# A change to a kernel

A Trainium2 kernel in raw Bass. Each change is traced through the code before it is run; then its result is given, and at the end why.

## The inputs

From the reference program:

~~~python
kernel_name = 'mk_prb_d2_jaxref_r8_b1c2cc'
~~~

The reference program's inputs, by name, type and shape:

~~~text
L0_attn_x: float32 [8, 256, 256]
L0_attn_W: float32 [256, 256]
L0_attn_lam_logit: float32 [4]
L0_attn_eta: float32 [4]
L0_attn_gamma: float32 [256]
L0_attn_beta: float32 [256]
L0_ffn_Wg: float32 [8, 256, 256]
L0_ffn_Wu: float32 [8, 256, 256]
L0_ffn_Wd: float32 [8, 256, 256]
L0_ffn_Ga: float32 [2, 256, 64]
L0_ffn_Gb: float32 [2, 64, 256]
L0_ffn_Ua: float32 [2, 256, 64]
L0_ffn_Ub: float32 [2, 64, 256]
L0_ffn_Da: float32 [2, 256, 64]
L0_ffn_Db: float32 [2, 64, 256]
L0_ffn_Wr: float32 [256, 8]
L0_ffn_temperature: float32 [1]
L1_attn_Wr: float32 [256, 256]
L1_attn_Wk: float32 [256, 256]
L1_attn_Wv: float32 [256, 256]
L1_attn_Wo: float32 [256, 256]
L1_attn_decay: float32 [256]
L1_attn_gn_weight: float32 [256]
L1_attn_gn_bias: float32 [256]
L1_ffn_gate_w: float32 [8, 256]
L1_ffn_expert_w: float32 [8, 256, 256]
L1_ffn_expert_b: float32 [8, 256]
~~~

## The kernel

This version passes the check below. Parts that the changes do not touch are left out, as marked.

~~~python
import math
from contextlib import ExitStack
import numpy as np
import concourse.bass as bass
from concourse import mybir
from concourse.alu_op_type import AluOpType as ALU
F32 = mybir.dt.float32
F32R = mybir.dt.float32r
I32 = mybir.dt.int32
U32 = mybir.dt.uint32
ACT = mybir.ActivationFunctionType
AX = mybir.AxisListType
P = 128
BATCH, TIME, D = 8, 256, 256
E = 8
RANK = 64
LORA = 6
KC = D // P
GB = 2
GT = GB * TIME
TILES = GT // P
# ... lines 22 to 28 stand in the diff
BIAS_ROWS = (0, 32, 64)
BIAS_K = 96
# ... lines 31 to 35 left out
ORDER = (2, 3, 4, 5, 6, 7, 0, 1)
NAMES = [f"gate{ORDER[0]}", f"up{ORDER[0]}"]
for _s in range(1, E):
# ... lines 39 to 45 stand in the diff
HALVES = (slice(0, TILES // 2), slice(TILES // 2, TILES))
LORA_NAMES = ("gate0", "up0", "gate1", "up1", "down0", "down1")
CHUNKS = ((0, 1), (1, 2), (2, 4), (4, 5), (5, 8), (8, 10), (10, 13), (13, 17), (17, 21), (21, 25), (25, 28),
# ... lines 49 to 57 stand in the diff
    def __init__(self, eng, sem):
        self.eng, self.sem, self.count = eng, sem, 0
# ... lines 60 to 63 left out
def build(nc, x, weights, lora_gu, lora_down, small, bias, gamma_row, beta_row, out):
    ctx = ExitStack()
    with ctx:
# ... lines 67 to 70 left out
        w_hi = sb("w_hi", [P, MATS, KC, D], F32R)
        w_lo_at = nc.sbuf_base
        w_lo = sb("w_lo", [P, MATS, KC, D], F32R)
# ... lines 74 to 78 left out
        beta = sb("beta", [P, D])
        carry_gain = sb("carry_gain", [P, KC, TIME])
# ... lines 81 to 85 left out
        decay, norm_w, norm_b = channel[:, 0, :], channel[:, 1, :], channel[:, 2, :]
# ... lines 87 to 93 left out
        ln = sb("ln", [P, TILES, D])
# ... lines 95 to 98 left out
        yT_hi = nc.alloc_sbuf_tensor_at("yT_hi", [P, KC, GT], F32R, offset=y_at)
        yT_lo = nc.alloc_sbuf_tensor_at("yT_lo", [P, KC, GT], F32R, offset=y_at + KC * GT * 4)
# ... lines 101 to 106 left out
        mid = sb("mid", [P, KC, GT])
        mid_hi = sb("mid_hi", [P, 2, KC, GT], F32R)
        mid_lo = sb("mid_lo", [P, 2, KC, GT], F32R)
# ... lines 110 to 115 stand in the diff
        mv0 = sb("mv0", [P, TILES, 2])
        rstd0 = sb("rstd0", [P, TILES])
# ... lines 118 to 125 left out
        stats_g = sb("stats_g", [P, GB, KC * 6])
# ... lines 127 to 153 left out
        G0, U0, G1, U1, D0, D1, M0, M1 = [
            ctx.enter_context(nc.psum_tensor(n, [P, 512], F32))
            for n in ("G0", "U0", "G1", "U1", "D0", "D1", "M0", "M1")]
        GU = [G0, U0, G1, U1]
        DN = [D0, D1]
        MT = [M0, M1]
# ... lines 160 to 169 left out
        xn_act_ready = sem("xn_act_ready")
        beta_loaded = sem("beta_loaded")
# ... lines 172 to 177 left out
        stored = sem("stored")
# ... lines 179 to 192 left out
        chain_back = sem("chain_back")
# ... lines 194 to 201 left out
        beta_added = sem("beta_added")
# ... lines 203 to 210 left out
        mid_ready = sem("mid_ready")
        mid_hi_ready = sem("mid_hi_ready")
        mid_lo_ready = sem("mid_lo_ready")
        down_ps = sem("down_ps")
        down_added = sem("down_added")
        yn_ready = sem("yn_ready")
# ... lines 217 to 219 left out
        logit1_ps = sem("logit1_ps")
# ... lines 221 to 226 left out
        rkv_ps = sem("rkv_ps")
        r_ready = sem("r_ready")
        att_out = sem("att_out")
# ... lines 230 to 233 left out
        att_hi_ready = sem("att_hi_ready")
        att_lo_ready = sem("att_lo_ready")
# ... lines 236 to 239 left out
        half_gu_ps = sem("half_gu_ps")
        half_silu_ready = sem("half_silu_ready")
        half_mid_ready = sem("half_mid_ready")
        half_mid_hi_ready = sem("half_mid_hi_ready")
        half_mid_lo_ready = sem("half_mid_lo_ready")
        half_down_ps = sem("half_down_ps")
        half_down_added = sem("half_down_added")
        def at(g, per, n):
            return g * per + n
        def w_at(tile, name, k, cols=slice(0, D)):
            return tile[:, WHERE[name], k, cols]
        def load_x(eng, g, half):
            rows = x[bass.ds(g * GT + half * 2 * P, 2 * P), :]
            eng.dma_start(xres[:, 2 * half:2 * half + 2, :], rows.rearrange("(t p) d -> p t d", p=P))\
# ... lines 254 to 259 stand in the diff
        @block.sync
        def _(sp):
            def load_chunk(c):
                first, end = CHUNKS[c]
                sp.dma_start(w_raw[:, first:end, :], weights[:, first:end, :]).then_inc(chunk_loaded[c], 16)
            def load_gu(e):
                rows = slice(e * RANK, (e + 1) * RANK)
                sp.dma_start(gu_factors[rows, :, :], lora_gu[rows, :, :]).then_inc(lora_gu_loaded[e], 16)
# ... lines 268 to 278 stand in the diff
            for row in BIAS_ROWS:
                sp.dma_start(bias_raw[row:row + E, :], bias[:, :]).then_inc(bias_loaded, 16)
            for c in range(7, len(CHUNKS)):
                load_chunk(c)
            sp.wait_ge(toep_made, 1)
            sp.dma_start(gamma[:, :], gamma_row[:, :].partition_broadcast(P)).then_inc(gamma_loaded, 16)
# ... lines 285 to 292 left out
        def _(pool):
# ... lines 294 to 304 left out
            def add_beta(g):
                pool.wait_ge(xn_ready, at(g, 2, 2))
                pool.wait_ge(xn_act_ready, at(g, 2, 2))
                for t in range(TILES):
                    last = nc.gpsimd.tensor_tensor(xres[:, t, :], xres[:, t, :], beta[:, :], ALU.add)
                last.then_inc(beta_added, 1)
            def split_low(first, end):
                for n in range(first, end):
                    pool.wait_ge(high_ready, n + 1)
                    flat = w_lo[:, n, :, :].rearrange("p k d -> p (k d)")
# ... lines 315 to 322 stand in the diff
            pool.wait_ge(mid_ready, at(0, 2 * E, 2 * 1 + 2))
# ... lines 324 to 333 stand in the diff
            row = BIAS_ROWS[1]
            nc.gpsimd.tensor_tensor(bias_w[row:row + E, :], bias_raw[row:row + E, :],
                                    bias_w[row:row + E, :].bitcast(F32), ALU.subtract).then_inc(bias_made, 1)
            pool.wait_ge(bias_made, 3)
            nc.gpsimd.memset(mean_w, 1.0 / P).then_inc(bias_made, 1)
            def scan_add(g):
# ... lines 340 to 344 left out
                pool.wait_ge(down_added, at(g, 2 * E, 2 * (SCAN_AT[g] + (g > 0)) + 2))
                for t in range(TILES):
                    pool.wait_ge(scan_scaled, at(g, TILES, t + 1))
                    nc.gpsimd.tensor_tensor(acc[:, t, :], acc[:, t, :], scan_part[:, t, :], ALU.add)\
                        .then_inc(scan_added, 1)
# ... lines 350 to 364 stand in the diff
                    split_low(36, MATS)
                att_low(g)
        @block.tensor
        def _(pe):
            def need(name):
                n = WHERE[name]
                if n in VECTOR_LOW:
                    pe.wait_ge(vector_low_ready, VECTOR_LOW.index(n) + 1)
                else:
                    pe.wait_ge(pool_low_ready, POOL_LOW.index(n) + 1)
            def passes(out_ap, pairs, first=True, last=True):
                n = 0
                for a_hi, a_lo, b_hi, b_lo in pairs:
                    for a, b in ((a_hi, b_hi), (a_hi, b_lo), (a_lo, b_hi)):
                        ins = nc.tensor.matmul(out_ap, a, b, start=(first and n == 0),
                                               stop=(last and n == 3 * len(pairs) - 1))
                        n += 1
                return ins
# ... lines 383 to 389 left out
            def transpose_x(g):
                for k in range(KC):
                    for t in range(TILES):
                        if k == 0:
                            if t < 2:
                                pe.wait_ge(xn_ready, at(g, 2, t + 1))
                            else:
                                pe.wait_ge(xn_act_ready, at(g, 2, t - 1))
# ... lines 398 to 412 stand in the diff
                    for half in range(2):
                        cols = slice((2 * b + half) * P, (2 * b + half + 1) * P)
                        ins = passes(MT[b][:, half * D:(half + 1) * D],
                                     [(xT_hi[:, k, cols], xT_lo[:, k, cols], w_at(w_hi, "mix", k),
                                       w_at(w_lo, "mix", k)) for k in range(KC)])
                    ins.then_inc(z_ps, 1)
            def scan(g):
                pe.wait_ge(z_lo_ready, at(g, GB, GB))
                now = (toep_hi[:, 0:P], toep_lo[:, 0:P])
                before = (toep_hi[:, P:TIME], toep_lo[:, P:TIME])
# ... lines 423 to 453 left out
            def down(g, e):
                need(f"down{ORDER[e]}")
                pe.wait_ge(mid_lo_ready, at(g, 2 * E, 2 * e + 2))
                for t in range(TILES):
                    if t % 2 == 0 and e:
                        pe.wait_ge(down_added, at(g, 2 * E, 2 * (e - 1) + t // 2 + 1))
                    cols = slice(t * P, (t + 1) * P)
                    ins = passes(DN[t // 2][:, (t % 2) * D:(t % 2 + 1) * D],
                                 [(mid_hi[:, e % 2, k, cols], mid_lo[:, e % 2, k, cols],
# ... lines 463 to 494 stand in the diff
                    for k in range(KC):
                        ins = nc.tensor.transpose(MT[k][:, t * P:(t + 1) * P], ln[:, t, k * P:(k + 1) * P],
# ... lines 497 to 505 stand in the diff
                    if c == 0:
                        need(name)
                    passes(bank[:, cols], [(w_at(w_hi, name, k, slice(c * P, (c + 1) * P)),
                                            w_at(w_lo, name, k, slice(c * P, (c + 1) * P)),
                                            yT_hi[:, k, cols], yT_lo[:, k, cols]) for k in range(KC)])\
                        .then_inc(rkv_ps, 1)
            def expert_pair(g, job):
# ... lines 513 to 516 left out
                bank = (GU + MT)[job % 6]
# ... lines 518 to 540 left out
            def project_o(g):
# ... lines 542 to 545 left out
                for t in range(TILES):
                    cols = slice(t * P, (t + 1) * P)
# ... lines 548 to 559 left out
            gate_up(0, 0, [1])
# ... lines 561 to 567 stand in the diff
                    if g == 0 and e == 2:
# ... lines 569 to 592 left out
                if nxt is not None:
# ... lines 594 to 604 left out
                    pe.wait_ge(mid_ready, at(nxt, 2 * E, 2))
                    pe.wait_ge(logit0_ready, at(nxt, 1, 1))
                    pe.wait_ge(down_added, at(g, 2 * E, 2 * E))
# ... lines 608 to 638 stand in the diff
                        transpose_gates(g)
# ... lines 640 to 649 left out
        def _(act):
            def copy(o, i):
# ... lines 652 to 658 stand in the diff
                else:
                    act.wait_ge(chunk_loaded[CHUNK_OF[n]], 16)
                copy(w_hi[:, n, :, :].rearrange("p k d -> p (k d)"), w_raw[:, n, :]).then_inc(high_ready, 1)
            def x_high(g):
                for k in range(KC):
                    act.wait_ge(xT_ps, at(g, KC, k + 1))
                    copy(xT_hi[:, k, :], MT[k][:, :]).then_inc(xT_hi_ready, 1)
            def z_high(g):
                for b in range(GB):
                    act.wait_ge(z_ps, at(g, GB, b + 1))
                    copy(z_hi[:, :, b, :], halves_of(MT[b])).then_inc(z_hi_ready, 1)
            def silu(g, e, c, mid_used=True):
                act.wait_ge(gu_ps, at(g, 4 * E, 4 * e + 2 * c + 1))
                if mid_used:
                    act.wait_ge(mid_lo_ready, at(g, 2 * E, 2 * (e - 1) + c + 1 if e else 0))
                nc.scalar.activation(mid[:, c, :], GU[2 * c][:, :], ACT.Silu).then_inc(silu_ready, 1)
            def mid_high(g, e, c):
# ... lines 676 to 691 stand in the diff
                nc.scalar.activation(th0[:, :, :], logit0[:, :, :], ACT.Tanh, scale=0.5).then_inc(route_act, 1)
# ... lines 693 to 698 left out
            def scan_norm(g):
                act.wait_ge(scan_stats_ready, at(g, 1, 1))
                for t in range(TILES):
                    nc.scalar.activation(scan_part[:, t, :], MT[t % 2][:, (t // 2) * D:(t // 2 + 1) * D],
                                         ACT.Identity, scale=rstd_h[:, t:t + 1], bias=shift_h[:, t:t + 1])\
                        .then_inc(scan_normed, 1)
# ... lines 705 to 711 left out
            nc.scalar.activation(lam[:, 0, :], lam[:, 0, :], ACT.Tanh, scale=0.5).then_inc(lam_tanh, 1)
            nc.scalar.activation(decay, decay, ACT.Tanh, scale=0.5).then_inc(decay_tanh, 1)
# ... lines 714 to 716 left out
            high(2)
            x_high(0)
# ... lines 719 to 729 stand in the diff
            silu(0, 1, 1)
            for c in range(KC):
                mid_high(0, 1, c)
# ... lines 733 to 739 stand in the diff
                    silu(g, e, 1)
# ... lines 741 to 746 left out
                    if split_weights:
                        for n in range(HIGH_BY[e - 1], HIGH_BY[e]):
                            high(n)
                    if e == 2 and nxt is not None:
# ... lines 751 to 779 stand in the diff
                    act.wait_ge(gap_ready, at(g, 1, 1))
                    nc.scalar.activation(th1[:, :], gap[:, :], ACT.Tanh, scale=0.5).then_inc(th1_ready, 1)
                if nxt is not None:
                    tanh_r(0, at(nxt, 2 * E, 1))
                    tanh_gap()
# ... lines 785 to 805 stand in the diff
        def _(dve):
# ... lines 807 to 810 left out
            back = Chain(dve, chain_back)
# ... lines 812 to 929 left out
            def mid_mul(g, e, chunks=range(KC)):
                for c in chunks:
                    dve.wait_ge(silu_ready, at(g, 2 * E, 2 * e + c + 1))
                    dve.wait_ge(gu_ps, at(g, 4 * E, 4 * e + 2 * c + 2))
                    v.tensor_tensor(mid[:, c, :], mid[:, c, :], GU[2 * c + 1][:, :], ALU.mult)\
                        .then_inc(mid_ready, 1)
            def mid_low(g, e, chunks=range(KC)):
                for c in chunks:
# ... lines 938 to 944 stand in the diff
                        dve.wait_ge(down_ps, at(g, 2 * E, 2 * e + t // 2 + 1))
                    ins = v.scalar_tensor_tensor(acc[:, t, :], DN[t // 2][:, (t % 2) * D:(t % 2 + 1) * D],
                                                 weight0[:, t, ORDER[e]:ORDER[e] + 1],
                                                 (acc if e else xres)[:, t, :],
                                                 ALU.mult, ALU.add)
# ... lines 950 to 983 stand in the diff
                for t in (2 * h, 2 * h + 1):
                    ins = v.bn_stats(stats1[:, t, :], acc[:, t, :])
                return ins
            def y_norm(g, last_stats, tiles=WHOLE):
                norm_end(back, last_stats, stats1, mv1, rstd1, tiles)
                for t in range(tiles.start, tiles.stop):
                    v.tensor_scalar(ln[:, t, :], acc[:, t, :], mv1[:, t, 0:1], rstd1[:, t:t + 1],
                                    ALU.subtract, ALU.mult).then_inc(yn_ready, 1)
            def y_low(g, part=0, tiles=WHOLE):
                cols = slice(tiles.start * P, tiles.stop * P)
                for k in range(KC):
                    dve.wait_ge(yT_hi_ready, at(g, KC, KC * part + k + 1))
                    low(yT_lo[:, k, cols], MT[k][:, cols], yT_hi[:, k, cols]).then_inc(yT_lo_ready, 1)
            def gates_start(g):
                dve.wait_ge(logit1_ps, at(g, 1, 1))
                back(v.tensor_copy(halves[:, :, :, :].rearrange("p t a e -> p (t a e)"), M1[:, 0:TILES * 2 * E]))
                v.tensor_tensor(logit1[:, :, :], halves[:, :, 0, :], halves[:, :, 1, :], ALU.add)\
                    .then_inc(logit1_read, 1)
                dve.wait_ge(logit1_read, at(g, 1, 1))
                top_two(back, logit1)
                v.tensor_tensor(gap[:, :], top_v[:, :, 0], top_v[:, :, 1], ALU.subtract).then_inc(gap_ready, 1)
            def gates_end(g):
                dve.wait_ge(th1_ready, at(g, 1, 1))
                v.tensor_scalar(top_w[:, :, 0], th1[:, :], 0.5, 0.5, ALU.mult, ALU.add)
                back(v.tensor_scalar(top_w[:, :, 1], th1[:, :], -0.5, 0.5, ALU.mult, ALU.add))
                back(v.tensor_tensor(picked[:, :, :, :], picked[:, :, :, :],
                                     top_w[:, :, :].unsqueeze(3).broadcast_to([P, TILES, 2, E]), ALU.mult))
                back(v.tensor_tensor(gates[:, :, :], picked[:, :, 0, :], picked[:, :, 1, :], ALU.add))
            def spread_gates(g):
                back(v.memset(gates_wide, 0.0))
                parts = gates_wide.rearrange("p t (n c) -> p t n c", n=len(BIAS_ROWS))[:, :, :, 0:E]
                for n in range(3):
                    ins = v.tensor_copy(parts[:, :, n, :].bitcast(F32R), gates[:, :, :])
# ... lines 1017 to 1027 stand in the diff
                    ins = v.tensor_tensor_scan(att[:, c, b, :], decay[:, c:c + 1].broadcast_to([P, TIME]),
                                               att[:, c, b, :], 0.0, ALU.mult, ALU.add)
                back(ins)
                dve.wait_ge(r_ready, at(g, KC, c + 1))
                v.scalar_tensor_tensor(ln[:, 2 * c:2 * c + 2, :].rearrange("p b t -> p (b t)"), mid[:, c, :], 1.0,
                                       ln[:, 2 * c:2 * c + 2, :].rearrange("p b t -> p (b t)"),
                                       ALU.add, ALU.mult).then_inc(att_out, 1)
# ... lines 1035 to 1090 left out
            def make_carry_gain(c):
                if c == 0:
                    dve.wait_ge(toep_made, 1)
                    dve.wait_ge(decay_tanh, 1)
                    setup(v.tensor_scalar(decay, decay, 0.5, 0.5, ALU.mult, ALU.add))
                    setup(v.tensor_scalar(decay, decay, 1e-7, None, ALU.max))
                p = carry_gain[:, c, :]
                d = decay[:, c:c + 1].broadcast_to([P, TIME - 1])
                setup(v.memset(p[:, 0:1], 1.0))
                setup(v.tensor_tensor_scan(p[:, 1:TIME], d, d, 1.0, ALU.mult, ALU.min))
                setup(v.tensor_scalar(p, p, 1e10, 1.0, ALU.mult, ALU.min))
            def split_routers():
                dve.wait_ge(small_loaded, 16)
                setup(v.reciprocal(inv_temp[:, :], temp))
                hi, lo = [routers[:, :, :, part, :].rearrange("p n k e -> p (n k) e") for part in range(2)]
# ... lines 1106 to 1112 left out
            def vector_low(n):
                dve.wait_ge(high_ready, n + 1)
                low(w_lo[:, n, :, :].rearrange("p k d -> p (k d)"), w_raw[:, n, :],
                    w_hi[:, n, :, :].rearrange("p k d -> p (k d)")).then_inc(vector_low_ready, 1)
            v.memset(xT_lo[:, 0, :].bitcast(F32), 0.0).then_inc(warm_made, 1)
            split_routers()
            x_norm(0, x_stats(0))
# ... lines 1120 to 1127 stand in the diff
            route_middle(0)
# ... lines 1129 to 1143 stand in the diff
                        mid_mul(g, e, [1])
                    mid_low(g, e)
# ... lines 1146 to 1151 left out
                    down_add(g, e - 1)
                    if e == NORM_AT[g] and nxt is not None:
# ... lines 1154 to 1188 stand in the diff
                    mid_mul(nxt, 0, [0])
                    y_low(g)
                    route_start(nxt)
# ... lines 1192 to 1208 stand in the diff
                    pair_add(g, job)
                    if job == 3:
# ... lines 1211 to 1237 left out
    router = np.stack([a(L0_ffn_Wr).reshape(KC, P, E), a(L1_ffn_gate_w).T.reshape(KC, P, E)]).transpose(2, 0, 1, 3)
# ... lines 1239 to 1262 left out
~~~

## The check

Each version is built for the chip and then run in the instruction-level simulator with its race detector on. The run must end, and the outputs must be finite and agree with the reference within bounds. A version can fail by a data race, a semaphore race, a deadlock, NaN or inf, wrong values, a read of memory that it has not written, or a refusal by the build. The simulator fills memory that was never written with NaN and refuses most reads of bytes that still belong to an earlier tile. The race detector takes semaphore waits and drains, with what follows from them, as order. Queue order serves between TensorE's matmuls and transposes, except in the row-tile case below; on another engine it does not order a compute instruction's write after an earlier compute instruction's read, whatever the distance. It also counts as data races, when nothing orders them, two engines on one PSUM bank and 32-partition quadrant, reads included; two matmuls from different row tiles of one tiling mode into one bank and quadrant; and two Pool instructions in which different Q7 cores both read or both write the same 16 partitions, the cores being counted from each operand's start partition. A wait on an engine's compute instruction covers its earlier compute instructions. Most reads of SBUF or PSUM bytes last written under another tensor's name are refused, padding included.

## Change 1, to the kernel above

~~~diff
--- before.py
+++ after.py
@@ -22,7 +22,10 @@
 GROUPS = BATCH // GB
 SCAN_AT = (5, 3, 3, 3)
 NORM_AT = (4, 5, 5, 5)
-UNITS = {(6, 0): 0, (7, 0): 1, (6, 1): 2, (7, 1): 3}
+SKEWED = (5, 6, 7)
+UNIT = {(e, h): len(SKEWED) * h + i for h in range(2) for i, e in enumerate(SKEWED)}
+UNIT_BANK = (0, 0, 0, 1, 0, 1)
+UNITS = len(UNIT)
 SCANS = 4
 PAIRS = E // 2
 JOBS = PAIRS * TILES
@@ -39,7 +42,7 @@
     NAMES += [f"gate{ORDER[_s]}", f"up{ORDER[_s]}", f"down{ORDER[_s - 1]}"]
     if _s == SCAN_AT[0]:
         NAMES += ["mix"]
-NAMES += [f"down{ORDER[E - 1]}", "r", "k", "v"] + [f"expert{_e}" for _e in range(E)] + ["o"]
+NAMES = NAMES[:-1] + ["r", "k", "v"] + NAMES[-1:] + [f"down{ORDER[E - 1]}"] + [f"expert{_e}" for _e in range(E)] + ["o"]
 WHERE = {name: n for n, name in enumerate(NAMES)}
 MATS = len(NAMES)
 WHOLE = slice(0, TILES)
@@ -49,9 +52,10 @@
           (28, 32), (32, 36), (36, 37))
 CHUNK_OF = {n: c for c, (first, end) in enumerate(CHUNKS) for n in range(first, end)}
 assert sorted(CHUNK_OF) == list(range(MATS))
-HIGH_BY = (7, 10, 14, 19, 23, 30, 34, MATS)
-VECTOR_LOW = (0, 1, 28, 29, 32, 33)
+HIGH_BY = (7, 10, 16, 21, 26, 32, 35, MATS)
+VECTOR_LOW = (0, 1)
 POOL_LOW = tuple(n for n in range(MATS) if n not in VECTOR_LOW)
+FIRST_BETA = 3
 WARMUPS = 20
 SMALL = 2 * KC * E + 2 * SCANS + 1 + 3 * KC
 class Chain:
@@ -110,6 +114,7 @@
         acc = sb("acc", [P, TILES, D])
         att_hi, att_lo = mid_hi[:, 1, :, :], mid_lo[:, 1, :, :]
         att = ln[:, :, :].rearrange("p (c b) t -> p c b t", c=KC)
+        att_late = ln[:, :, :].rearrange("p (b c) t -> p c b t", c=KC)
         gates_wide = mid[:, 1, 0:TILES * BIAS_K].rearrange("p (t c) -> p t c", t=TILES)
         gatesT = nc.alloc_sbuf_tensor_at("gatesT", [BIAS_K, GT], F32R, offset=mid_at)
         stats0 = sb("stats0", [P, TILES, 6])
@@ -254,6 +259,10 @@
                 .then_inc(x_loaded[half], 16)
         def half_cols(h):
             return slice(h * TIME, (h + 1) * TIME)
+        def per_batch(a):
+            return a.rearrange("p (b t) -> p b t", b=GB)
+        def att_of(g):
+            return att if g < GROUPS - 1 else att_late
         def halves_of(bank):
             return bank[:, :].rearrange("p (n d) -> p n d", n=2)
         block = ctx.enter_context(nc.Block())
@@ -268,11 +277,11 @@
             sp.sem_inc(stored, 16 * TILES)
             sp.sem_inc(result_ready, TILES)
             load_x(sp, 0, 0)
-            for c in range(5):
+            for c in range(6):
                 load_chunk(c)
+            sp.dma_start(beta[:, :], beta_row[:, :].partition_broadcast(P)).then_inc(beta_loaded, 16)
             load_gu(0)
-            for c in range(5, 7):
-                load_chunk(c)
+            load_chunk(6)
             load_gu(1)
             sp.dma_start(down_factors[:, :, :], lora_down[:, :, :]).then_inc(lora_down_loaded, 16)
             sp.wait_ge(bias_made, 1)
@@ -315,8 +324,7 @@
                     nc.gpsimd.tensor_tensor(flat, w_raw[:, n, :],
                                             w_hi[:, n, :, :].rearrange("p k d -> p (k d)").bitcast(F32),
                                             ALU.subtract).then_inc(pool_low_ready, 1)
-            pool.wait_ge(beta_loaded, 16)
-            add_beta(0)
+            pool.wait_ge(xn_act_ready, 2)
             split_low(2, 4)
             pool.wait_ge(toep_made, 1)
             split_low(4, 7)
@@ -324,10 +332,14 @@
             split_low(7, 8)
             pool.wait_ge(routed, 1)
             split_low(8, 14)
-            pool.wait_ge(mid_ready, at(0, 2 * E, 2 * 4 + 1))
-            split_low(14, 17)
+            pool.wait_ge(beta_loaded, 16)
+            pool.wait_ge(down_added, at(0, 2 * E, 2 * FIRST_BETA))
+            for t in range(TILES):
+                ins = nc.gpsimd.tensor_tensor(acc[:, t, :], acc[:, t, :], beta[:, :], ALU.add)
+            ins.then_inc(beta_added, 1)
+            split_low(14, 20)
             pool.wait_ge(xn_ready, at(1, 2, 2))
-            split_low(17, 28)
+            split_low(20, 32)
             pool.wait_ge(bias_loaded, 16 * 3)
             nc.gpsimd.tensor_copy(bias_w[:, :], bias_raw[0:BIAS_K, :]).then_inc(bias_made, 1)
             pool.wait_ge(bias_made, 2)
@@ -350,15 +362,16 @@
             def att_low(g):
                 for c in range(KC):
                     pool.wait_ge(att_hi_ready, at(g, KC, c + 1))
-                    nc.gpsimd.tensor_tensor(att_lo[:, c, :], ln[:, 2 * c:2 * c + 2, :].rearrange("p b t -> p (b t)"),
-                                            att_hi[:, c, :].bitcast(F32), ALU.subtract).then_inc(att_lo_ready, 1)
+                    nc.gpsimd.tensor_tensor(per_batch(att_lo[:, c, :]), att_of(g)[:, c, :, :],
+                                            per_batch(att_hi[:, c, :]).bitcast(F32), ALU.subtract)\
+                        .then_inc(att_lo_ready, 1)
             for g in range(GROUPS):
                 scan_add(g)
                 if 0 < g < GROUPS - 1:
                     add_beta(g + 1)
                 if g == 0:
                     pool.wait_ge(yn_ready, TILES)
-                    split_low(30, 32)
+                    split_low(32, 34)
                     pool.wait_ge(gain_ready, 1)
                     split_low(34, 36)
                     add_beta(1)
@@ -398,15 +411,14 @@
                         ins = nc.tensor.transpose(MT[k][:, t * P:(t + 1) * P], ln[:, t, k * P:(k + 1) * P],
                                                   ident[:, :])
                     ins.then_inc(xT_ps, 1)
-            def router(bank, layer, hi, lo, done, tiles=WHOLE):
-                for t in range(tiles.start, tiles.stop):
+            def router(bank, layer, hi, lo, done):
+                for t in range(TILES):
                     cols = slice(t * P, (t + 1) * P)
                     for n, (part, k) in enumerate([(part, k) for part in (hi, lo) for k in range(KC)]):
                         ins = nc.tensor.matmul(bank[:, t * 2 * E:(t + 1) * 2 * E], part[:, k, cols],
                                                routers[:, layer, k, :, :].rearrange("p a e -> p (a e)"),
                                                start=n == 0, stop=n == 2 * KC - 1)
-                if tiles.stop == TILES:
-                    ins.then_inc(done, 1)
+                ins.then_inc(done, 1)
             def scan_input(g):
                 need("mix")
                 for b in range(GB):
@@ -463,32 +475,47 @@
                                    w_at(w_hi, f"down{ORDER[e]}", k), w_at(w_lo, f"down{ORDER[e]}", k)) for k in range(KC)])
                     if t % 2:
                         ins.then_inc(down_ps, 1)
-            def gate_up_half(g, e, h, chunks=range(KC)):
-                cols = half_cols(h)
-                for c in chunks:
+            def gate_up_half(g, e, h):
+                u, cols = UNIT[e, h], half_cols(h)
+                for c in range(KC):
                     for up in range(2):
-                        if UNITS[e, h] == 0:
+                        if u == 0:
                             pe.wait_ge(mid_ready if up else silu_ready, at(g, 2 * E, 2 * (e - 1) + c + 1))
                         else:
-                            pe.wait_ge(half_mid_ready if up else half_silu_ready, 2 * (UNITS[e, h] - 1) + c + 1)
+                            pe.wait_ge(half_mid_ready if up else half_silu_ready, 2 * (u - 1) + c + 1)
                         name = f"{'up' if up else 'gate'}{ORDER[e]}"
                         passes(GU[2 * c + up][:, cols], [(w_at(w_hi, name, k, slice(c * P, (c + 1) * P)),
                                                           w_at(w_lo, name, k, slice(c * P, (c + 1) * P)),
                                                           xT_hi[:, k, cols], xT_lo[:, k, cols]) for k in range(KC)])\
                             .then_inc(half_gu_ps, 1)
             def down_half(g, e, h):
-                pe.wait_ge(half_mid_lo_ready, 2 * UNITS[e, h] + 2)
-                if e == 6:
-                    pe.wait_ge(down_added, at(g, 2 * E, 2 * (e - 1) + h + 1))
+                u = UNIT[e, h]
+                pe.wait_ge(half_mid_lo_ready, 2 * u + 2)
+                if u == 0:
+                    pe.wait_ge(down_added, at(g, 2 * E, 2 * (e - 1) + 1))
                 else:
-                    pe.wait_ge(half_down_added, UNITS[e - 1, h] + 1)
+                    pe.wait_ge(down_added, at(g, 2 * E, 2 * SKEWED[0]))
+                    before = [n for n in range(u) if UNIT_BANK[n] == UNIT_BANK[u]]
+                    if before:
+                        pe.wait_ge(half_down_added, before[-1] + 1)
                 for i in range(2):
                     cols = slice((2 * h + i) * P, (2 * h + i + 1) * P)
-                    ins = passes(DN[h][:, i * D:(i + 1) * D],
+                    ins = passes(DN[UNIT_BANK[u]][:, i * D:(i + 1) * D],
                                  [(mid_hi[:, e % 2, k, cols], mid_lo[:, e % 2, k, cols],
                                    w_at(w_hi, f"down{ORDER[e]}", k), w_at(w_lo, f"down{ORDER[e]}", k))
                                   for k in range(KC)])
                 ins.then_inc(half_down_ps, 1)
+            def project_rkv_half(g, h):
+                cols = half_cols(h)
+                for name, bank in (("r", GU[2 * h]), ("k", GU[2 * h + 1]), ("v", DN[h])):
+                    if name == "v":
+                        pe.wait_ge(half_down_added, UNITS - 1 + h)
+                    for c in range(KC):
+                        ins = passes(bank[:, half_cols(c)], [(w_at(w_hi, name, k, slice(c * P, (c + 1) * P)),
+                                                              w_at(w_lo, name, k, slice(c * P, (c + 1) * P)),
+                                                              yT_hi[:, k, cols], yT_lo[:, k, cols])
+                                                             for k in range(KC)])
+                    ins.then_inc(rkv_ps, 1)
             def transpose_y(g, tiles=WHOLE):
                 for t in range(tiles.start, tiles.stop):
                     pe.wait_ge(yn_ready, at(g, TILES, t + 1))
@@ -497,9 +524,9 @@
                                                   ident[:, :])
                         if t == tiles.stop - 1:
                             ins.then_inc(yT_ps, 1)
-            def logits(g, parts=1, tiles=WHOLE):
+            def logits(g, parts=1):
                 pe.wait_ge(yT_lo_ready, at(g, KC, KC * parts))
-                router(M1, 1, yT_hi, yT_lo, logit1_ps, tiles)
+                router(M1, 1, yT_hi, yT_lo, logit1_ps)
             def project_rkv(g, c, tiles=WHOLE):
                 cols = slice(tiles.start * P, tiles.stop * P)
                 for name, bank in (("r", GU[2 * c]), ("k", GU[2 * c + 1]), ("v", DN[c])):
@@ -561,7 +588,7 @@
             pe.wait_ge(routers_ready, 1)
             router(M0, 0, xT_hi, xT_lo, logit0_ps)
             def group(g, nxt):
-                for e in range(1, E if nxt is not None else 6):
+                for e in range(1, E if nxt is not None else SKEWED[0]):
                     gate_up(g, e)
                     if e == SCAN_AT[g] + 1:
                         scan(g)
@@ -608,31 +635,29 @@
                     for c in range(KC):
                         project_rkv(g, c)
                 else:
+                    gate_up_half(g, 5, 0)
+                    down(g, 4)
                     gate_up_half(g, 6, 0)
-                    down(g, 5)
+                    down_half(g, 5, 0)
                     gate_up_half(g, 7, 0)
                     down_half(g, 6, 0)
-                    gate_up_half(g, 6, 1, [0])
+                    gate_up_half(g, 5, 1)
                     down_half(g, 7, 0)
-                    gate_up_half(g, 6, 1, [1])
+                    gate_up_half(g, 6, 1)
+                    down_half(g, 5, 1)
                     gate_up_half(g, 7, 1)
-                    down_half(g, 6, 1)
                     pe.wait_ge(scan_normed, at(g, TILES, TILES))
                     transpose_y(g, HALVES[0])
+                    down_half(g, 6, 1)
                     down_half(g, 7, 1)
+                    pe.wait_ge(half_silu_ready, 2 * UNITS)
+                    pe.wait_ge(half_mid_ready, 2 * UNITS)
                     pe.wait_ge(yT_lo_ready, at(g, KC, KC))
-                    pe.wait_ge(half_silu_ready, 2 * UNITS[7, 1] + 2)
-                    pe.wait_ge(half_mid_ready, 2 * UNITS[7, 1] + 2)
-                    pe.wait_ge(half_down_added, UNITS[7, 0] + 1)
-                    project_rkv(g, 0, HALVES[0])
-                    pe.wait_ge(half_down_added, UNITS[7, 1] + 1)
-                    project_rkv(g, 1, HALVES[0])
-                    logits(g, 1, HALVES[0])
+                    project_rkv_half(g, 0)
                     transpose_y(g, HALVES[1])
                     pe.wait_ge(yT_lo_ready, at(g, KC, 2 * KC))
-                    project_rkv(g, 0, HALVES[1])
-                    project_rkv(g, 1, HALVES[1])
-                    logits(g, 2, HALVES[1])
+                    project_rkv_half(g, 1)
+                    logits(g, parts=2)
                 for job in range(JOBS):
                     expert_pair(g, job)
                     if job == 4:
@@ -652,7 +677,6 @@
                 return nc.scalar.activation(o, i, ACT.Copy)
             act.dma_start(small_in[:, :], small[:, :]).then_inc(small_loaded, 16)
             load_x(act, 0, 1)
-            act.dma_start(beta[:, :], beta_row[:, :].partition_broadcast(P)).then_inc(beta_loaded, 16)
             def high(n):
                 if NAMES[n] in LORA_NAMES:
                     act.wait_ge(lora_added, LORA_NAMES.index(NAMES[n]) + 1)
@@ -676,16 +700,16 @@
                 act.wait_ge(mid_ready, at(g, 2 * E, 2 * e + c + 1))
                 copy(mid_hi[:, e % 2, c, :], mid[:, c, :]).then_inc(mid_hi_ready, 1)
             def silu_half(g, e, h, c):
-                cols = half_cols(h)
-                act.wait_ge(half_gu_ps, 4 * UNITS[e, h] + 2 * c + 1)
-                if e == 6:
+                u, cols = UNIT[e, h], half_cols(h)
+                act.wait_ge(half_gu_ps, 4 * u + 2 * c + 1)
+                if e == SKEWED[0]:
                     act.wait_ge(mid_lo_ready, at(g, 2 * E, 2 * (e - 1) + c + 1))
                 else:
-                    act.wait_ge(half_mid_lo_ready, 2 * UNITS[e - 1, h] + c + 1)
+                    act.wait_ge(half_mid_lo_ready, 2 * (u - 1) + c + 1)
                 nc.scalar.activation(mid[:, c, cols], GU[2 * c][:, cols], ACT.Silu).then_inc(half_silu_ready, 1)
             def mid_high_half(g, e, h, c):
                 cols = half_cols(h)
-                act.wait_ge(half_mid_ready, 2 * UNITS[e, h] + c + 1)
+                act.wait_ge(half_mid_ready, 2 * UNIT[e, h] + c + 1)
                 copy(mid_hi[:, e % 2, c, cols], mid[:, c, cols]).then_inc(half_mid_hi_ready, 1)
             def route_start(g):
                 act.wait_ge(logit0_ready, at(g, 1, 1))
@@ -719,11 +743,11 @@
             high(3)
             silu(0, 0, 0, mid_used=False)
             high(4)
+            high(5)
             silu(0, 0, 1, mid_used=False)
+            high(6)
             for c in range(KC):
                 mid_high(0, 0, c)
-            high(5)
-            high(6)
             route_start(0)
             silu(0, 1, 0)
             route_exp(0)
@@ -733,7 +757,7 @@
             for n in range(7, 10):
                 high(n)
             def group(g, nxt, split_weights=False):
-                for e in range(2 if split_weights else 1, E if nxt is not None else 6):
+                for e in range(2 if split_weights else 1, E if nxt is not None else SKEWED[0]):
                     if e == SCAN_AT[g] + 2:
                         scan_norm(g)
                     silu(g, e, 0)
@@ -751,29 +775,36 @@
                         act.wait_ge(down_added, at(g, 2 * E, 2))
                         for half in range(2):
                             load_x(act, nxt, half)
-                if nxt is None:
-                    for h in range(2):
-                        for e in (6, 7):
-                            for c in range(KC):
-                                silu_half(g, e, h, c)
-                            for c in range(KC):
-                                mid_high_half(g, e, h, c)
-                if nxt is not None:
-                    x_high(nxt)
-                    silu(nxt, 0, 0)
-                for part, tiles in enumerate([WHOLE] if nxt is not None else HALVES):
+                def y_high(part, tiles):
                     cols = slice(tiles.start * P, tiles.stop * P)
                     for k in range(KC):
                         act.wait_ge(yT_ps, at(g, KC, KC * part + k + 1))
                         copy(yT_hi[:, k, cols], MT[k][:, cols]).then_inc(yT_hi_ready, 1)
                 if nxt is not None:
+                    x_high(nxt)
+                    silu(nxt, 0, 0)
+                    y_high(0, WHOLE)
                     mid_high(nxt, 0, 0)
                     route_start(nxt)
                     silu(nxt, 0, 1)
                     mid_high(nxt, 0, 1)
-                def tanh_r(c, mid_used, parts=1):
-                    act.wait_ge(rkv_ps, at(g, 6, 3 * c + 1 + 6 * (parts - 1)))
-                    act.wait_ge(mid_lo_ready if parts == 1 else half_mid_lo_ready, mid_used)
+                else:
+                    scan_norm(g)
+                    for h in range(2):
+                        for e in SKEWED:
+                            for c in range(KC):
+                                silu_half(g, e, h, c)
+                            for c in range(KC):
+                                mid_high_half(g, e, h, c)
+                    y_high(0, HALVES[0])
+                def tanh_r_half(h):
+                    act.wait_ge(rkv_ps, at(g, 6, 3 * h + 1))
+                    act.wait_ge(half_mid_lo_ready, 2 * UNITS if h else UNITS)
+                    nc.scalar.activation(mid[:, :, half_cols(h)], GU[2 * h][:, :].rearrange("p (c t) -> p c t", c=KC),
+                                         ACT.Tanh, scale=0.5).then_inc(r_ready, 1)
+                def tanh_r(c, mid_used):
+                    act.wait_ge(rkv_ps, at(g, 6, 3 * c + 1))
+                    act.wait_ge(mid_lo_ready, mid_used)
                     nc.scalar.activation(mid[:, c, :], GU[2 * c][:, :], ACT.Tanh, scale=0.5)\
                         .then_inc(r_ready, 1)
                 def tanh_gap():
@@ -785,21 +816,21 @@
                     route_exp(nxt)
                     tanh_r(1, at(nxt, 2 * E, 2))
                 else:
-                    for c in range(KC):
-                        tanh_r(c, 2 * UNITS[7, 1] + 2, parts=2)
+                    tanh_r_half(0)
+                    y_high(1, HALVES[1])
+                    tanh_r_half(1)
                     tanh_gap()
                 act.wait_ge(gatesT_ps, at(g, 1, 1))
                 copy(gatesT[:, :], D0[0:BIAS_K, :]).then_inc(gatesT_ready, 1)
                 act.wait_ge(gain_ready, at(g, 1, 1))
                 for c in range(KC):
                     for b in range(GB):
-                        nc.scalar.activation(att[:, c, b, :], att[:, c, b, :], ACT.Identity,
+                        nc.scalar.activation(att_of(g)[:, c, b, :], att_of(g)[:, c, b, :], ACT.Identity,
                                              scale=gain_g[:, c, b:b + 1], bias=shift_g[:, c, b:b + 1])\
                             .then_inc(normed, 1)
                 for c in range(KC):
                     act.wait_ge(normed, at(g, 4, GB * (c + 1)))
-                    copy(att_hi[:, c, :], ln[:, 2 * c:2 * c + 2, :].rearrange("p b t -> p (b t)"))\
-                        .then_inc(att_hi_ready, 1)
+                    copy(per_batch(att_hi[:, c, :]), att_of(g)[:, c, :, :]).then_inc(att_hi_ready, 1)
             for g in range(GROUPS):
                 group(g, g + 1 if g < GROUPS - 1 else None, split_weights=g == 0)
         @block.vector
@@ -938,7 +969,7 @@
                     dve.wait_ge(mid_hi_ready, at(g, 2 * E, 2 * e + c + 1))
                     low(mid_lo[:, e % 2, c, :], mid[:, c, :], mid_hi[:, e % 2, c, :]).then_inc(mid_lo_ready, 1)
             def down_add(g, e, halves=range(2)):
-                if e == 0:
+                if e == (0 if g else FIRST_BETA):
                     dve.wait_ge(beta_added, at(g, 1, 1))
                 for t in [2 * h + i for h in halves for i in range(2)]:
                     if t % 2 == 0:
@@ -950,34 +981,54 @@
                     if t % 2:
                         ins.then_inc(down_added, 1)
             def mid_mul_half(g, e, h, c):
-                cols = half_cols(h)
-                dve.wait_ge(half_silu_ready, 2 * UNITS[e, h] + c + 1)
-                dve.wait_ge(half_gu_ps, 4 * UNITS[e, h] + 2 * c + 2)
+                u, cols = UNIT[e, h], half_cols(h)
+                dve.wait_ge(half_silu_ready, 2 * u + c + 1)
+                dve.wait_ge(half_gu_ps, 4 * u + 2 * c + 2)
                 v.tensor_tensor(mid[:, c, cols], mid[:, c, cols], GU[2 * c + 1][:, cols], ALU.mult)\
                     .then_inc(half_mid_ready, 1)
             def mid_low_half(g, e, h):
                 cols = half_cols(h)
                 for c in range(KC):
-                    dve.wait_ge(half_mid_hi_ready, 2 * UNITS[e, h] + c + 1)
+                    dve.wait_ge(half_mid_hi_ready, 2 * UNIT[e, h] + c + 1)
                     low(mid_lo[:, e % 2, c, cols], mid[:, c, cols], mid_hi[:, e % 2, c, cols])\
                         .then_inc(half_mid_lo_ready, 1)
             def down_add_half(g, e, h):
-                dve.wait_ge(half_down_ps, UNITS[e, h] + 1)
-                if e == 6:
-                    dve.wait_ge(down_added, at(g, 2 * E, 2 * (e - 1) + h + 1))
+                u = UNIT[e, h]
+                dve.wait_ge(half_down_ps, u + 1)
+                if e == SKEWED[0]:
+                    dve.wait_ge(down_added, at(g, 2 * E, 2 * e))
                 else:
-                    dve.wait_ge(half_down_added, UNITS[e - 1, h] + 1)
+                    dve.wait_ge(half_down_added, u)
                 for i in range(2):
                     t = 2 * h + i
-                    ins = v.scalar_tensor_tensor(acc[:, t, :], DN[h][:, i * D:(i + 1) * D],
+                    ins = v.scalar_tensor_tensor(acc[:, t, :], DN[UNIT_BANK[u]][:, i * D:(i + 1) * D],
                                                  weight0[:, t, ORDER[e]:ORDER[e] + 1], acc[:, t, :],
                                                  ALU.mult, ALU.add)
                 ins.then_inc(half_down_added, 1)
             def y_stats_half(g, h):
-                dve.wait_ge(half_down_added, UNITS[7, h] + 1)
+                dve.wait_ge(half_down_added, UNIT[SKEWED[-1], h] + 1)
                 for t in (2 * h, 2 * h + 1):
                     ins = v.bn_stats(stats1[:, t, :], acc[:, t, :])
                 return ins
+            def attention_half_start(g, h):
+                dve.wait_ge(rkv_ps, at(g, 6, 3 * h + 2))
+                back(v.tensor_tensor(att_late[:, :, h, :], GU[2 * h + 1][:, :].rearrange("p (c t) -> p c t", c=KC),
+                                     carry_gain[:, :, :], ALU.mult))
+            def attention_half_end(g, h):
+                dve.wait_ge(rkv_ps, at(g, 6, 3 * h + 3))
+                back(v.tensor_tensor(att_late[:, :, h, :], att_late[:, :, h, :],
+                                     DN[h][:, :].rearrange("p (c t) -> p c t", c=KC), ALU.mult))
+                for c in range(KC):
+                    ins = v.tensor_tensor_scan(att_late[:, c, h, :], decay[:, c:c + 1].broadcast_to([P, TIME]),
+                                               att_late[:, c, h, :], 0.0, ALU.mult, ALU.add)
+                back(ins)
+                dve.wait_ge(r_ready, at(g, KC, h + 1))
+                v.scalar_tensor_tensor(att_late[:, :, h, :], mid[:, :, half_cols(h)], 1.0, att_late[:, :, h, :],
+                                       ALU.add, ALU.mult).then_inc(att_out, 1)
+                dve.wait_ge(att_out, at(g, KC, h + 1))
+                for c in range(KC):
+                    ins = v.bn_stats(stats_g[:, h, 6 * c:6 * c + 6], att_late[:, c, h, :])
+                back(ins)
             def y_add(g, h):
                 down_add(g, E - 1, [h])
                 dve.wait_ge(down_added, at(g, 2 * E, 2 * (E - 1) + h + 1))
@@ -1017,11 +1068,11 @@
                 back(ins)
                 low(parts[:, :, 2, :].bitcast(F32R), gates[:, :, :], parts[:, :, 2, :].bitcast(F32R))\
                     .then_inc(gates_ready, 1)
-            def attention(g, c, parts=1):
-                dve.wait_ge(rkv_ps, at(g, 6, 6 * (parts - 1) + 3 * c + 2))
+            def attention(g, c):
+                dve.wait_ge(rkv_ps, at(g, 6, 3 * c + 2))
                 back(v.tensor_tensor(att[:, c, :, :], GU[2 * c + 1][:, :].rearrange("p (b t) -> p b t", b=GB),
                                      carry_gain[:, c, :].unsqueeze(1).broadcast_to([P, GB, TIME]), ALU.mult))
-                dve.wait_ge(rkv_ps, at(g, 6, 6 * (parts - 1) + 3 * c + 3))
+                dve.wait_ge(rkv_ps, at(g, 6, 3 * c + 3))
                 back(v.tensor_tensor(att[:, c, :, :], att[:, c, :, :],
                                      DN[c][:, :].rearrange("p (b t) -> p b t", b=GB), ALU.mult))
                 for b in range(GB):
@@ -1120,8 +1171,10 @@
             vector_low(0)
             x_low(0)
             vector_low(1)
-            make_scan_matrix(range(SCANS))
-            mid_mul(0, 0)
+            make_scan_matrix((0, 1))
+            mid_mul(0, 0, [0])
+            make_scan_matrix((2, 3))
+            mid_mul(0, 0, [1])
             mid_low(0, 0)
             route_start(0, M0)
             mid_mul(0, 1, [0])
@@ -1129,15 +1182,12 @@
             route_best(0)
             mid_mul(0, 1, [1])
             def group(g, nxt, first=False):
-                for e in range(1, E if nxt is not None else 6):
+                for e in range(1, E if nxt is not None else SKEWED[0]):
                     if not (first and e == 1):
                         mid_mul(g, e, [0])
                         if first and e in (3, 4, 5):
                             add_lora(2 * e - 6)
                             add_lora(2 * e - 5)
-                        if first and e in (6, 7):
-                            vector_low(VECTOR_LOW[2 * e - 10])
-                            vector_low(VECTOR_LOW[2 * e - 9])
                         if e == NORM_AT[g] and nxt is not None:
                             dve.wait_ge(stored, at(g, 16 * TILES, 16 * TILES))
                             stats = x_stats(nxt)
@@ -1154,35 +1204,43 @@
                         x_norm(nxt, stats)
                     if e == SCAN_AT[g]:
                         z_low(g)
-                    if first and e in (3, 5):
-                        make_carry_gain((e - 3) // 2)
+                    if first and e in (2, 5):
+                        make_carry_gain(e // 3)
                 if nxt is not None:
                     x_low(nxt)
                 if nxt is None:
-                    for c in range(KC):
-                        mid_mul_half(g, 6, 0, c)
-                    mid_low_half(g, 6, 0)
+                    def mids(e, h):
+                        for c in range(KC):
+                            mid_mul_half(g, e, h, c)
+                        mid_low_half(g, e, h)
+                    mids(5, 0)
+                    down_add(g, 4)
+                    mids(6, 0)
                     dve.wait_ge(scan_added, at(g, TILES, TILES))
-                    down_add(g, 5)
-                    for c in range(KC):
-                        mid_mul_half(g, 7, 0, c)
-                    mid_low_half(g, 7, 0)
+                    down_add_half(g, 5, 0)
+                    mids(7, 0)
                     down_add_half(g, 6, 0)
-                    mid_mul_half(g, 6, 1, 0)
+                    mids(5, 1)
                     down_add_half(g, 7, 0)
                     stats = y_stats_half(g, 0)
+                    mid_mul_half(g, 6, 1, 0)
+                    dve.wait_ge(stored, at(g, 16 * TILES, 16 * TILES))
+                    y_norm(g, stats, HALVES[0])
                     mid_mul_half(g, 6, 1, 1)
                     mid_low_half(g, 6, 1)
-                    dve.wait_ge(stored, at(g, 16 * TILES, 16 * TILES))
-                    y_norm(g, stats, HALVES[0])
-                    for c in range(KC):
-                        mid_mul_half(g, 7, 1, c)
-                    mid_low_half(g, 7, 1)
+                    down_add_half(g, 5, 1)
+                    mids(7, 1)
+                    y_low(g, 0, HALVES[0])
                     down_add_half(g, 6, 1)
-                    y_low(g, 0, HALVES[0])
                     down_add_half(g, 7, 1)
                     y_norm(g, y_stats_half(g, 1), HALVES[1])
+                    attention_half_start(g, 0)
                     y_low(g, 1, HALVES[1])
+                    attention_half_end(g, 0)
+                    attention_half_start(g, 1)
+                    attention_half_end(g, 1)
+                    gates_start(g)
+                    gates_end(g)
                 else:
                     y_add(g, 0)
                     y_norm(g, y_add(g, 1))
@@ -1192,17 +1250,11 @@
                     mid_low(nxt, 0, [0])
                     mid_mul(nxt, 0, [1])
                     mid_low(nxt, 0, [1])
-                if nxt is not None:
                     gates_start(g)
                     route_middle(nxt)
                     attention(g, 0)
                     gates_end(g)
                     attention(g, 1)
-                else:
-                    attention(g, 0, parts=2)
-                    gates_start(g)
-                    attention(g, 1, parts=2)
-                    gates_end(g)
                 moments_start(g)
                 spread_gates(g)
                 for job in range(JOBS):
~~~

### Trace

1. Hunks in order:
   - constants: `SKEWED`, `UNIT`, `UNIT_BANK`, `NAMES` order, `HIGH_BY`, `VECTOR_LOW=(0,1)`, `FIRST_BETA=3`.
   - `att_late`, `per_batch`, `att_of`: views of `ln` and `att_hi`.
   - SP and ACT: the `beta` DMA moves to SP, chunks are reordered.
   - Pool: `add_beta(0)` goes, beta is added to `acc` later, and the splits are regrouped.
   - PE: last group's experts 5, 6, 7 run in halves on GU and DN banks, and r/k/v run per batch.
   - ACT: early highs reordered, explicit `scan_norm`, `y_high`, `tanh_r_half`.
   - DVE: half helpers, `attention_half_start/end`, split scan matrix, carry gain at e=2 and 5, new tail.

2. Names. Through up1 the indices are 0..22: mix 17, gate0 18, up0 19, down7 20, gate1 21, up1 22. Then r, k, v are 23..25, down0 26, down1 27, experts 28..35, o 36, so MATS is 37 and the CHUNKS assert holds. Pool's splits run 2-4, 4-7, 7-8, 8-14, 14-20, 20-32, 32-34, 34-36, 36-37, which is every index of `POOL_LOW` in order. `need` therefore counts correctly. Host packing is left out.

3. Can an ACT `high` hang on `lora_added`? At e=3 ACT does 16..20 and needs counts 1 and 2. DVE issues `add_lora(0)`, `add_lora(1)` at e=3 right after `mid_mul(3,[0])`. At e=4, 21 and 22 need 3 and 4, given at DVE e=4. At e=5, 26 and 27 need 5 and 6, given at DVE e=5. Each trails `silu(e,0)`, issued before the highs. No cycle here.

4. Beta in group 0. `down_add(0,0)` reads `xres` without beta. Pool waits `down_added` 2*3=6, so experts 0..2 are in `acc`, then adds beta. `if e == (0 if g else FIRST_BETA)` makes `down_add(0,3)` wait `beta_added` 1. Can Pool reach its add? It first needs highs up to 13, done at ACT e=2 (10..15), and PE's work through e=4 needs only indices up to 13. Pool's add waits on DVE e=3 and DVE blocks at e=4. Later groups wait g+1, matching one increment per group. Ordered both ways, and beta enters once.

5. The removed `mid_ready` 9 wait before `split_low(14, ...)`: the split still waits `high_ready` n+1, and ACT's high waits for the chunk or the LoRA add. Whether other tensors lie over `w_lo` is left out.

6. `make_scan_matrix((0, 1))`: the body is unprinted. The first call now precedes `mid_mul(0,0,[0])`, which needs only matrices 0 and 1, whose lows DVE has made. `toep_made` follows without a visible cycle.

7. `scan_norm` in the last group. SCAN_AT[3]=3 and the loop ends at e=4, so `e == SCAN_AT[g] + 2` never holds; the explicit `scan_norm(g)` replaces it. Could DVE's scan statistics have sat at e=5 and been lost? Formerly ACT ran `scan_norm` before `silu(3,5,0)`, and DVE's e=5 pass opened with `mid_mul(g,5,[0])`, needing that silu. The statistics must thus have been issued by e=4. Pool's `scan_add(3)` needs `down_added` 2*4+2=10 in the group; `down_add(g,4)` supplies it before DVE waits `scan_added`. That holds.

8. Units: (5,0)=0, (6,0)=1, (7,0)=2, (5,1)=3, (6,1)=4, (7,1)=5. PE's down order is 0,1,2,3,4,5, matching `half_down_ps` u+1. D0: unit 0 waits `down_added` 9, the D0 read of expert 4. Unit 1 waits `half_down_added` 1, unit 2 waits 2, unit 4 waits 3. D1: unit 3 waits `down_added` 10, unit 5 waits 4. Every reuse of a bank follows its last DVE read.

9. GU: unit 0 waits expert 4's silu and mid per c; unit u waits `2 * (u - 1) + c + 1`. So even the other half of the bank is not written during a read.

10. `mid_hi[:, e % 2]` has no explicit wait on the down matmuls. Could (7,0) overwrite unit 0's operand? PE issues `down_half(5,0)` before `gate_up_half(7,0)`, and `half_gu_ps` of unit 2 covers it. The Trainium skill's TensorE page says matmuls complete in program order. Likewise `down(4)` precedes `gate_up_half(6,0)`, and `down_half(5,1)` precedes `gate_up_half(7,1)`.

11. Tail walk. DVE: mids(5,0), `down_add(4)`, mids(6,0), `down_add_half(5,0)`, mids(7,0), add(6,0), mids(5,1), add(7,0), statistics at `half_down_added` 3. PE's `down_half(7,0)` needs mid_lo 6 and added 2, both earlier on DVE. `y_norm` half 0 precedes mids(7,1); PE's `gate_up_half(7,1)` precedes `transpose_y`, so ACT reaches `y_high`. DVE's `y_low(0)` then feeds PE. Add(6,1) waits 4, add(7,1) waits 5, final statistics 6. No circular wait.

12. r/k/v by half: PE waits silu and mid 12, then `half_down_added` 5 for D0 (last reader unit 4) and 6 for D1 (unit 5). Each bank gets two closed groups of 256 columns; the PSUM page says `first_mm` clears bits, not data, so the first half survives. `rkv_ps` has six increments, and DVE waits 2, 3, 5, 6.

13. M banks: transposes of half 1 follow `yT_lo_ready` KC, hence both readers. Logits follow 2*KC, so M1 is free.

14. `att_late` tile is 2*b+c. Half 0 writes `ln` tiles 0 and 1 after `rkv_ps` 2, which covers PE's transposes of them; tiles 2 and 3 wait count 5. `tanh_r_half` waits mid_lo 6 or 12, and `r_ready` counts 1 and 2. Does `y_low(1)` cycle? It needs ACT's `y_high(1)`, after `tanh_r_half(0)`, which needs `rkv_ps` 1, already issued. In each DVE tensor op one input is PSUM at most.

15. `spread_gates` overwrites `mid[:,1]`, read by DVE itself; `dve.wait_ge(att_out, at(g, KC, h + 1))` orders that. `att_hi` and `att_lo` use column b*256+t through `per_batch`, matching `att_of`. `expert_pair`'s waits and `moments_start` are left out; `att_out` still pairs with GU[2h], GU[2h+1] as it did with c.

16. Weighing: no printed line leaves a race, a cycle or a wrong index. The riskiest new access is DN reuse by uneven units, closed by `pe.wait_ge(half_down_added, before[-1] + 1)`. The remaining doubt lies in unprinted scan-matrix and expert waits. The forecast is a pass.

Verdict before the run: it passes the check (chance of passing: 78 in 100).

### Result

The version passed the check. It also gave the right result on a Trainium2 chip.

## Why change 1 passed

A near version failed with a data race:

~~~text
RaceCondition: Single-core race (core 0)
WRITE(ln) without proper synchronization with prior op WRITE(ln) which is DVE instruction #1011, but this WRITE is only synchronized with DVE instructions through #1010.
Prior Instruction I-6062 : DVE TensorScalarPtr wait:S[chain_back]>=199 out=[dt.float32@ln_set+512:[[1024, 128], [1, 256]]] in=[dt.float32@acc_set+512:[[1024, 128], [1, 256]], dt.float32@mv1_set+4:[[8, 128], [1, 1]], dt.float32@rstd1_set+2:[[4, 128], [1, 1]]] op0=AluOpType.subtract reverse0=False op1=AluOpType.mult reverse1=False apply_transpose=False is_tensor_scalar_addr=False is_scalar_tensor_tensor=False is_tensor_tensor_scan=False negate_second_output=False  update:S[yn_ready]++1
[cut]
~~~

From that version to this one (the hunks that bear on the fault; 3 others are left out):

~~~diff
--- before.py
+++ after.py
@@ -115,4 +115,5 @@
         att_hi, att_lo = mid_hi[:, 1, :, :], mid_lo[:, 1, :, :]
         att = ln[:, :, :].rearrange("p (c b) t -> p c b t", c=KC)
+        att_late = ln[:, :, :].rearrange("p (b c) t -> p c b t", c=KC)
         gates_wide = mid[:, 1, 0:TILES * BIAS_K].rearrange("p (t c) -> p t c", t=TILES)
         gatesT = nc.alloc_sbuf_tensor_at("gatesT", [BIAS_K, GT], F32R, offset=mid_at)
@@ -1008,20 +1013,20 @@
             def attention_half_start(g, h):
                 dve.wait_ge(rkv_ps, at(g, 6, 3 * h + 2))
-                back(v.tensor_tensor(att[:, :, h, :], GU[2 * h + 1][:, :].rearrange("p (c t) -> p c t", c=KC),
+                back(v.tensor_tensor(att_late[:, :, h, :], GU[2 * h + 1][:, :].rearrange("p (c t) -> p c t", c=KC),
                                      carry_gain[:, :, :], ALU.mult))
             def attention_half_end(g, h):
                 dve.wait_ge(rkv_ps, at(g, 6, 3 * h + 3))
-                back(v.tensor_tensor(att[:, :, h, :], att[:, :, h, :],
+                back(v.tensor_tensor(att_late[:, :, h, :], att_late[:, :, h, :],
                                      DN[h][:, :].rearrange("p (c t) -> p c t", c=KC), ALU.mult))
                 for c in range(KC):
-                    ins = v.tensor_tensor_scan(att[:, c, h, :], decay[:, c:c + 1].broadcast_to([P, TIME]),
-                                               att[:, c, h, :], 0.0, ALU.mult, ALU.add)
+                    ins = v.tensor_tensor_scan(att_late[:, c, h, :], decay[:, c:c + 1].broadcast_to([P, TIME]),
+                                               att_late[:, c, h, :], 0.0, ALU.mult, ALU.add)
                 back(ins)
                 dve.wait_ge(r_ready, at(g, KC, h + 1))
-                v.scalar_tensor_tensor(att[:, :, h, :], mid[:, :, half_cols(h)], 1.0, att[:, :, h, :],
+                v.scalar_tensor_tensor(att_late[:, :, h, :], mid[:, :, half_cols(h)], 1.0, att_late[:, :, h, :],
                                        ALU.add, ALU.mult).then_inc(att_out, 1)
                 dve.wait_ge(att_out, at(g, KC, h + 1))
                 for c in range(KC):
-                    ins = v.bn_stats(stats_g[:, h, 6 * c:6 * c + 6], att[:, c, h, :])
+                    ins = v.bn_stats(stats_g[:, h, 6 * c:6 * c + 6], att_late[:, c, h, :])
                 back(ins)
             def y_add(g, h):
~~~

`y_norm` and the last group's attention share `ln`, and `attention_half_start(g, 0)` runs before `y_low(g, 1, HALVES[1])`. The line that keeps it right is `att_late = ln[:, :, :].rearrange("p (b c) t -> p c b t", c=KC)`: tile 2*b+c, so half 0 writes tiles 0 and 1. Those tiles were transposed before `project_rkv_half(g, 0)`, and `dve.wait_ge(rkv_ps, at(g, 6, 3 * h + 2))` covers the transposes and, through `yn_ready`, the `y_norm` writes. Half 1 writes tiles 2 and 3 after count 5, past `transpose_y(g, HALVES[1])`.

The near version used `att`, tile 2*c+b, so half 0 wrote tiles 0 and 2. I-6062 writes `ln_set+512` and reads `mv1_set+4` and `rstd1_set+2`: tile 2 of `y_norm` half 1, with update `yn_ready`. The later write is cut; it is likely the `tensor_tensor` of `attention_half_start(g, 0)`. Count 2 follows only half 0's tiles, so it does not cover I-6062, which is #1011; the cover "through #1010" likely comes from the `chain_back` wait that I-6062 itself carries.

The rule comes from the message, with the later write taken to be that DVE one: program order on DVE does not by itself order two overlapping writes. From the code, nothing ordered that write against PE's transpose of tile 2 either, so normalised y could be lost (not run).

The trace in hindsight. The forecast was right. Step 14 decided it: "Half 0 writes `ln` tiles 0 and 1 after `rkv_ps` 2", with tiles 2 and 3 after count 5, is exactly what separates the two versions. It names PE's transposes; the earlier `y_norm` write is covered by the same chain through `yn_ready`. Step 16 ranked DN reuse as the riskiest access, while the near version broke on `ln`.

Recounted: `MATS` 37, unit waits 9, 10, 1, 2, 3, 4, and `rkv_ps` 2, 3, 5, 6 all agree.

Steps 2 (host packing), 5, 6, 7 (scan statistics) and 15 (expert waits) rested partly on left-out lines; the pass settles those doubts for the simulator, and the chip gave the right result.

To carry over. When work on a shared buffer is split by another axis than before, list the tiles each half touches under the view's index order. Then check that the wait before the first half covers every earlier write and read of those tiles, same-engine writes included.
